# A change to a kernel

A Trainium2 kernel in Tile for eight cores. Each change is traced through the code before it is run; then its result is given, and at the end why.

## The inputs

From the reference program:

~~~python
kernel_name = 'mk_macaron_d1_jaxref_r8_287038'
~~~

The reference program's inputs, by name, type and shape, before any split over the cores:

~~~text
L0_attn_x: bfloat16 [4, 512, 128]
L0_attn_w_qkv: bfloat16 [384, 128]
L0_attn_w_o: bfloat16 [128, 128]
L0_ffn_Wqkv: bfloat16 [6, 128, 3072]
L0_ffn_q_scale: bfloat16 [6, 64]
L0_ffn_k_scale: bfloat16 [6, 64]
L0_ffn_Wo: bfloat16 [6, 1024, 128]
L0_ffn_ln_g: bfloat16 [6, 128]
L0_ffn_ln_b: bfloat16 [6, 128]
L0_ffn_W1: bfloat16 [6, 128, 682]
L0_ffn_b1: bfloat16 [6, 682]
L0_ffn_W2: bfloat16 [6, 341, 128]
L0_ffn_b2: bfloat16 [6, 128]
~~~

## The kernel

This version passes the check below. Parts that the changes do not touch are left out, as marked.

~~~python
import numpy as np
import ml_dtypes
from concourse import bass, mybir
from concourse.libnrt import (
    PhysicalAddress,
    get_dma_mask_from_physical,
    logical_to_physical_core_id,
)
F32 = mybir.dt.float32
BF = mybir.dt.bfloat16
ACT = mybir.ActivationFunctionType
ALU = mybir.AluOpType
AX = mybir.AxisListType
ET = mybir.EngineType
NB = ml_dtypes.bfloat16
DEPTH, HEADS, DH, W = 6, 16, 64, 32
DIN = 341
def input_shard_spec():
    return {}
def _tables():
    c = {}
    half = np.arange(0, DH, 2, dtype=np.float64)
    inv = 1.0 / 10000.0 ** (half / DH)
    t = np.arange(-W, 256, dtype=np.float64)
    fr = np.concatenate([inv, inv])[:, None] * t[None, :]
    base = (half + 0.4 * DH) / (1.4 * DH)
    sc = np.concatenate([base, base])[:, None] ** ((t - 112) / (W // 2))[None, :]
    d2 = lambda a: np.concatenate([a, a], 0).astype(NB)
    c["qc"], c["qs"] = d2(np.cos(fr) * sc), d2(np.sin(fr) * sc)
    c["kc"], c["ks"] = d2(np.cos(fr) / sc), d2(np.sin(fr) / sc)
    R = np.zeros((128, 128), np.float32)
    for b in (0, 64):
        for d in range(32):
            R[b + d + 32, b + d] = -1.0
            R[b + d, b + d + 32] = 1.0
    c["rot"] = R.astype(NB)
    c["eye"] = np.eye(128, dtype=np.float32).astype(NB)
    c["cen"] = (np.eye(128) - 1.0 / 128).astype(NB)
    c["avg"] = np.full((128, 128), 1.0 / 128, np.float32).astype(NB)
    ind = np.zeros((128, 2, 32), np.float32)
    indT = np.zeros((128, 8, 128), np.float32)
    for j in range(8):
        for hp in range(2):
# ... lines 44 to 57 left out
    c["mask"] = m.reshape(128, 512).astype(NB)
    c["mask8"] = np.stack([(m0 if r % 2 == 0 else m).reshape(128, 512) for r in range(8)]).astype(NB)
    par = np.zeros((8, 128, 9), np.float32)
    for r in range(8):
        par[r, :, 0] = r % 2
        par[r, :, 1 + r] = 1.0
# ... lines 64 to 70 stand in the diff
class Plan:
    def __init__(self):
        self.ops = []
# ... lines 74 to 77 left out
    def op(self, eng, dur, fn, r=(), w=(), tab=None, t0=0.0, lag=0.0, after=(), bias=0.0):
        o = Op()
        o.i, o.eng, o.dur, o.fn, o.tab, o.t0, o.lag, o.bias = len(self.ops), eng, dur, fn, tab, t0, lag, bias
        deps = {a.i for a in after if a is not None}
        o.banks_new, o.banks_use = [], []
        for k in r:
            if k in self.lastw:
                deps.add(self.lastw[k])
        for k in w:
            if k in self.lastw:
                deps.add(self.lastw[k])
            deps.update(self.readers.get(k, ()))
        for k in r:
            self.readers.setdefault(k, set()).add(o.i)
        for k in w:
            self.lastw[k] = o.i
            self.readers[k] = set()
        for k in {*r, *w}:
            if k[0] == "#":
                if k not in self.bank_refs:
                    self.bank_refs[k] = 0
                    o.banks_new.append(k)
                self.bank_refs[k] += 1
                o.banks_use.append(k)
        deps.discard(o.i)
        o.deps = deps
        self.ops.append(o)
        return o
    def schedule(self):
        ops = self.ops
        succ = [[] for _ in ops]
        for o in ops:
            for d in o.deps:
                succ[d].append(o.i)
# ... lines 112 to 118 stand in the diff
        free = {e: 0.0 for e in ready}
        bank_free = [0.0] * NBANK
        bank_pool = list(range(NBANK))
        refs = dict(self.bank_refs)
        rel = {}
        tab = None
        left = len(ops)
        order = []
        avail = [o.t0 for o in ops]
        while left:
# ... lines 129 to 150 left out
            if o.tab:
                o.lag = o.lag
                if o.tab != tab:
                    tab = o.tab
# ... lines 155 to 184 left out
def kernel(tc, ins, outs):
    nc = tc.nc
    out = outs[0]
    V, A, G, T = nc.vector, nc.scalar, nc.gpsimd, nc.tensor
    pid = nc.partition_id()
    tabs = {k: nc.inline_tensor(v, name=f"tab_{k}") for k, v in _tables().items()}
    xflat = ins["L0_attn_x"].rearrange("b s d -> (b s) d")
# ... lines 192 to 194 left out
    ):
        def const(name, shape, dt=BF):
            return cp.tile(shape, dt, name=name)
        scratch = {}
        def tmp(name, shape, dt=BF):
            if name not in scratch:
                scratch[name] = cp.tile(shape, dt, name=name)
            return scratch[name]
        banks = [pp.tile([128, 512], F32, name=f"bank{i}") for i in range(NBANK)]
        pl = Plan()
        op = pl.op
# ... lines 206 to 215 stand in the diff
            C[k] = const("c_" + k, [128, n])
            eng.dma_start(out=C[k][:], in_=tabs[k][:, :])
        for k, n in (("eye", 128), ("avg", 128), ("rot", 128)):
            table(nc.scalar, k, n)
        Wq, Wo, W1, W2, Rq, Dq, Rk, Dk, W1g = ([None] * DEPTH for _ in range(9))
        w1i, w2i, wqi, woi = ins["L0_ffn_W1"], ins["L0_ffn_W2"], ins["L0_ffn_Wqkv"], ins["L0_ffn_Wo"]
        for l in range(DEPTH):
            Wq[l] = const(f"wq{l}", [128, 3072])
# ... lines 224 to 230 stand in the diff
            for nm, arr in (("rq", Rq), ("dq", Dq), ("rk", Rk), ("dk", Dk)):
                arr[l] = const(f"{nm}{l}", [128, 128])
        nc.sync.dma_start(out=Wq[0][:, 0:1024], in_=wqi[0, :, 0:1024])
        nc.sync.dma_start(out=Wq[0][:, 1024:2048], in_=wqi[0, :, 1024:2048])
        nc.sync.dma_start(out=Wq[0][:, 2048:3072], in_=wqi[0, :, 2048:3072])
        for k, n in (("qc", 288), ("qs", 288), ("kc", 288), ("ks", 288), ("ind", 64), ("indT", 1024), ("mask", 512), ("cen", 128)):
            table(nc.scalar, k, n)
        mask0 = const("mask0", [128, 512])
        nc.sync.dma_start(out=mask0[:], in_=tabs["mask8"][bass.ds(pid, 1), :, :].rearrange("o p f -> (o p) f"))
        ind = C["ind"][:].rearrange("p (j h) -> p j h", j=2)
        indT = C["indT"][:].rearrange("p (j h) -> p j h", j=8)
        qsc = const("qsc", [128, DEPTH])
        ksc = const("ksc", [128, DEPTH])
        qsf = const("qsf", [128, DEPTH], F32)
        ksf = const("ksf", [128, DEPTH], F32)
        gb = const("gb", [128, DEPTH])
        bb = const("bb", [128, DEPTH])
        gf = const("gf", [128, DEPTH], F32)
        with nc.allow_non_contiguous_dma(reason="small vectors"):
            for hp in range(2):
                nc.gpsimd.dma_start(out=qsc[64 * hp : 64 * hp + 64, :], in_=ins["L0_ffn_q_scale"].rearrange("l d -> d l"))
# ... lines 252 to 263 stand in the diff
            nc.sync.dma_start(out=W1[l][:, 384:725], in_=w1i[l, :, 341:682])
            nc.sync.dma_start(out=W2[l][:, 0:2, :], in_=w2i[l, 0:256, :].rearrange("(j p) d -> p j d", p=128))
            nc.sync.dma_start(out=W2[l][0:85, 2, :], in_=w2i[l, 256:341, :])
            if l < DEPTH - 1:
                nc.sync.dma_start(out=Wq[l + 1][:], in_=wqi[l + 1])
        wmv = const("wmv", [128, 128])
        wmo = const("wmo", [128, 128])
        nc.sync.dma_start(out=wmv[:], in_=ins["L0_attn_w_qkv"][256:384, :])
        nc.sync.dma_start(out=wmo[:], in_=ins["L0_attn_w_o"][:, :])
        ln16 = const("ln16", [128, 1], F32)
        epst = const("epst", [128, 1], F32)
# ... lines 275 to 299 stand in the diff
            V.memset(GT[t][:, :, 0:1], 0.0)
            V.memset(GT[t][:, :, 129:130], 0.0)
            V.memset(VN[t][:, :, 64:65], 1.0)
            V.memset(VS[t][:, :, 64:65], 1.0)
        esum = const("esum", [128, 8], F32)
        every = const("every", [128, 8, 256])
# ... lines 306 to 309 left out
        op(DVE, 70, lambda: V.tensor_copy(gf[:], gb[:]), w=["gf"])
        def prep(l):
            t0 = 0.0 if l == 0 else 16000.0 * l - 8000.0
            for nm, arr, sc_, src in (("rq", Rq, qsf, "rot"), ("dq", Dq, qsf, "eye"), ("rk", Rk, ksf, "rot"), ("dk", Dk, ksf, "eye")):
                def f(arr=arr, sc_=sc_, src=src):
                    if l == 0:
                        V.tensor_scalar(arr[l][:], C[src][:], sc_[:, l : l + 1], None, ALU.mult)
                    else:
                        G.tensor_scalar(arr[l][:], C[src][:], sc_[:, l : l + 1], None, ALU.mult)
# ... lines 319 to 340 stand in the diff
            op(ACTE, 320, lambda: A.activation(lnsq[:, n0:], lnxc[:, n0:], ACT.Square), r=["lnxc"], w=["lnsq"])
            op(PE, 130, lambda: T.matmul(B(f"#lv{u}")[:, 0:n], C["avg"][:], lnsq[:, n0:], start=True, stop=True), r=["lnsq"], w=[f"#lv{u}"])
# ... lines 343 to 359 stand in the diff
                even, odd = (logical_to_physical_core_id(lo + k, arm.node_id_4) for k in range(2))
                return rank, odd, get_dma_mask_from_physical(even, odd)
# ... lines 362 to 468 stand in the diff
                        sv = [B(s)[:].rearrange("p (e j a) -> p e j a", e=2, j=8) for s in S]
                        for hp in range(2):
                            T.matmul(B(S[hp])[:], C["eye"][:], mk[:], start=True, stop=False)
                        for j in range(8):
# ... lines 473 to 480 stand in the diff
                    O = tmp(f"O{t}", [128, 16, 64])
                    rd = tmp(f"rd{t}", [128, 16], F32)
                    parts = ((0, 6), (6, 6), (12, 4))
                    AVb = [f"#av{b}.{u}" for b in range(3)]
                    tps = f"#tp.{u}"
                    def avv(b):
                        n = parts[b][1]
                        return B(AVb[b])[:, 0 : n * 65].rearrange("p (h d) -> p h d", h=n)
                    def f_av():
                        for ph in range(2):
                            for b, (h0, n) in enumerate(parts):
                                for dh in range(n):
                                    h = h0 + dh
                                    for w in ((0, 1) if ph == 0 else (2, 3)):
# ... lines 495 to 501 stand in the diff
                        def f_tp(b=b, h0=h0, n=n):
                            tp = B(tps)[:].bitcast(BF)
                            for j in range(h0 // 2, (h0 + n) // 2):
                                T.transpose(tp[:, 128 * j : 128 * j + 128], O[:, 2 * j : 2 * j + 2, :].rearrange("p h d -> p (h d)"), C["eye"][:])
                        op(PE, n // 2 * 56, f_tp, r=[f"O{t}{b}"], w=[tps])
                    for b, (j0, nj) in enumerate(((0, 6), (6, 2))):
                        op(ACTE, (nj * 128 + 62) / 1.2, lambda j0=j0, nj=nj: A.activation(OT[t][:, j0 : j0 + nj, 1:129], B(tps)[:].bitcast(BF)[:, 128 * j0 : 128 * (j0 + nj)].rearrange("p (j a) -> p j a", j=nj), ACT.Copy), r=[tps], w=[f"OT{t}{b}"])
                    po = f"#po.{u}"
                    def f_wo():
                        for j in range(8):
                            T.matmul(B(po)[0:64, 0:129], Wo[l][:, j, 0:64], OT[t][:, j, 1:130], start=(j == 0), stop=(j == 7))
                            T.matmul(B(po)[64:128, 0:129], Wo[l][:, j, 64:128], OT[t][:, j, 0:129], start=(j == 0), stop=(j == 7))
                    op(PE, 8 * 57, f_wo, r=[f"OT{t}0", f"OT{t}1"], w=[po])
# ... lines 515 to 521 stand in the diff
                    mr = ["xsM.0"] if t == 0 else ["xsM.1", "xsM.b"]
                    s2, rl, xn = tmp(f"s2{t}", [128, 128]), tmp(f"rl{t}", [128, 128], F32), tmp(f"xn{t}", [128, 128])
                    pc, pv = f"#pc.{u}", f"#pvar.{u}"
                    pg, pa = f"#pg.{u}", f"#pa.{u}"
                    op(PE, 56, lambda: T.matmul(B(pc)[:, 0:128], C["cen"][:], xsM[:, c0 : c0 + 128], start=True, stop=True), r=mr, w=[pc])
                    op(ACTE, 158, lambda: A.activation(s2[:], B(pc)[:, 0:128], ACT.Square), r=[pc], w=[f"s2{t}"])
                    op(PE, 56, lambda: T.matmul(B(pv)[:, 0:128], C["avg"][:], s2[:], start=True, stop=True), r=[f"s2{t}"], w=[pv])
                    op(ACTE, 250, lambda: A.activation(rl[:], B(pv)[:, 0:128], ACT.Ln, bias=epst[:]), r=[pv], w=[f"rl{t}"], tab="E")
                    op(ACTE, 200, lambda: A.activation(rl[:], rl[:], ACT.Exp, scale=-0.5), r=[f"rl{t}"], w=[f"rl{t}"], tab="E")
                    op(DVE, 203, lambda: V.tensor_tensor(xn[:], B(pc)[:, 0:128], rl[:], ALU.mult), r=[pc, f"rl{t}"], w=[f"xn{t}"])
# ... lines 532 to 537 left out
                if part == 2:
                    pg, pa = f"#pg.{u}", f"#pa.{u}"
                    ge = tmp(f"ge{t}", [128, 384])
                    op(ACTE, 375, lambda: A.activation(ge[:], B(pg)[:, 0:384], ACT.Gelu), r=[pg], w=[f"ge{t}"], tab="G", after=[gel[(1, i, "#pg")]])
                    op(DVE, 469, lambda: V.tensor_tensor(GT[t][:, :, 1:129], B(pa)[:, 0:384].rearrange("p (m a) -> p m a", m=3), ge[:].rearrange("p (m a) -> p m a", m=3), ALU.mult), r=[pa, f"ge{t}"], w=[f"GT{t}"])
                    py = f"#py.{u}"
                    def f_w2():
                        T.matmul(B(py)[0:64, 0:129], b2[:, l, 0:64], ones[:, 1:130], start=True, stop=False)
                        T.matmul(B(py)[64:128, 0:129], b2[:, l, 64:128], ones[:, 0:129], start=True, stop=False)
                        for m in range(3):
                            T.matmul(B(py)[0:64, 0:129], W2[l][:, m, 0:64], GT[t][:, m, 1:130], start=False, stop=(m == 2))
# ... lines 549 to 558 stand in the diff
                        tile_layer(0, i, part)
                        tile_layer(1, i, part)
# ... lines 561 to 578 stand in the diff
            op(PE, 60, f_wo_t, w=["#woT"], t0=60000)
            op(DVE, 200, lambda: V.tensor_copy(woT[:], B("#woT")[:].bitcast(BF)[:, 0:128]), r=["#woT"], w=["woT"])
            op(PE, 60, lambda: T.matmul(B("#MT")[:, 0:128], wmv[:], woT[:], start=True, stop=True), r=["woT"], w=["#MT"])
            op(DVE, 200, lambda: V.tensor_copy(MT[:], B("#MT")[:, 0:128]), r=["#MT"], w=["MT"])
            def f_gather():
                inc = cc.remote_dma_broadcast_einops(esum[:], part_[:], remote_sem=s_sum, repeat="R p f -> S p (R f)")
                cc.wait_inc(s_sum, inc, acquire=[esum[:]])
            op(POOL, 300, f_gather, r=["part"], w=["esum"], lag=2500)
            op(DVE, 70, lambda: V.tensor_tensor(es2[:], esum[:], par[:, 1:9], ALU.mult), r=["esum"], w=["es2"])
            op(DVE, 70, lambda: V.reduce_sum(ssum[:], es2[:], axis=AX.X), r=["es2"], w=["ssum"])
# ... lines 589 to 596 stand in the diff
            fin, mine = tmp("fin", [128, 256]), tmp("mine", [128, 256])
            unshift(fin, 0, "fin")
            def f_ft():
                for t in range(2):
                    T.transpose(B("#fT")[:].bitcast(BF)[:, 128 * t : 128 * t + 128], fin[:, 128 * t : 128 * t + 128], C["eye"][:])
            op(PE, 120, f_ft, r=["fin"], w=["#fT"])
            op(DVE, 340, lambda: V.tensor_copy(mine[:], B("#fT")[:].bitcast(BF)[:, 0:256]), r=["#fT"], w=["mine"])
            def f_out():
                inc = cc.remote_dma_broadcast_einops(every[:], mine[:], remote_sem=s_out, repeat="R p f -> S p R f")
                cc.wait_inc(s_out, inc, acquire=[every[:]])
# ... lines 607 to 613 stand in the diff
                        A.preload_act_table_set("natural_log_exp_and_others" if cur == "E" else "gelu_and_others")
                    o.fn()
        oflat = out.rearrange("b s d -> (b s) d")
        for q, eng in enumerate((nc.sync, nc.scalar, nc.gpsimd, nc.sync)):
            eng.dma_start(out=oflat[512 * q : 512 * q + 512, :].rearrange("(r t p) d -> p r t d", p=128, t=2),
                          in_=every[:, 2 * q : 2 * q + 2, :].rearrange("p r (t d) -> p r t d", t=2))
~~~

## The check

Each version is built for the chip and then run in the instruction-level simulator with its race detector on. The run must end, and the outputs must be finite and agree with the reference within bounds. A version can fail by a data race, a semaphore race, a deadlock, NaN or inf, wrong values, a read of memory that it has not written, or a refusal by the build. The simulator fills memory that was never written with NaN and refuses most reads of bytes that still belong to an earlier tile. Tile gives a tile its slot at its first write; tiles of one tag take their slots in the order in which the code first writes them, while other ready work may be reordered; a deadlock over slots is found when the kernel is built. The race detector takes semaphore waits and drains, with what follows from them, as order. Queue order serves between TensorE's matmuls and transposes, except in the row-tile case below; on another engine it does not order a compute instruction's write after an earlier compute instruction's read, whatever the distance. It also counts as data races, when nothing orders them, two engines on one PSUM bank and 32-partition quadrant, reads included; two matmuls from different row tiles of one tiling mode into one bank and quadrant; and two Pool instructions in which different Q7 cores both read or both write the same 16 partitions, the cores being counted from each operand's start partition. A wait on an engine's compute instruction covers its earlier compute instructions. Most reads of SBUF or PSUM bytes last written under another tensor's name are refused, padding included.

## Change 1, to the kernel above

~~~diff
--- before.py
+++ after.py
@@ -64,7 +64,8 @@
         par[r, :, 1 + (r ^ 1)] = 1.0
     c["par8"] = par
     return c
-PE, ACTE, DVE, POOL = ET.PE, ET.Activation, ET.DVE, ET.Pool
+PE, ACTE, DVE, POOL, SPE = ET.PE, ET.Activation, ET.DVE, ET.Pool, ET.SP
+COL = 0.53
 NBANK = 8
 class Op:
     __slots__ = ("i", "eng", "dur", "fn", "deps", "tab", "t0", "banks_new", "banks_use", "lag", "prio", "start", "end", "bias", "nsucc")
@@ -112,7 +113,7 @@
         for o in reversed(ops):
             o.prio = o.dur + o.bias + max([ops[k].prio + self.hop(o, ops[k]) for k in succ[o.i]], default=0.0)
         ndep = [len(o.deps) for o in ops]
-        ready = {e: [] for e in (PE, ACTE, DVE, POOL)}
+        ready = {e: [] for e in (PE, ACTE, DVE, POOL, SPE)}
         for o in ops:
             if not ndep[o.i]:
                 ready[o.eng].append(o.i)
@@ -206,10 +207,10 @@
         def B(key):
             return banks[pl.slot[key]]
         xtok = const("xtok", [128, 2, 128])
-        xhal = const("xhal", [33, 128])
+        xhal = const("xhal", [1, 128])
         par = const("par", [128, 9], F32)
         nc.sync.dma_start(out=xtok[:], in_=xflat[bass.ds(pid * 256, 256), :].rearrange("(t p) d -> p t d", p=128))
-        nc.sync.dma_start(out=xhal[:], in_=xflat[bass.ds((pid // 2) * 512 + 223, 33), :])
+        nc.sync.dma_start(out=xhal[:], in_=xflat[bass.ds((pid // 2) * 512 + 255, 1), :])
         nc.sync.dma_start(out=par[:], in_=tabs["par8"][bass.ds(pid, 1), :, :].rearrange("o p f -> (o p) f"))
         C = {}
         def table(eng, k, n):
@@ -224,7 +225,7 @@
             Wo[l] = const(f"wo{l}", [128, 8, 128])
             W1[l] = const(f"w1_{l}", [128, 768])
             W2[l] = const(f"w2_{l}", [128, 3, 128])
-            W1g[l] = const(f"w1g{l}", [128, 768])
+            W1g[l] = W1[l]
             G.memset(W1[l][:, 341:384], 0.0)
             G.memset(W1[l][:, 725:768], 0.0)
             G.memset(W2[l][:, 2, :], 0.0)
@@ -252,12 +253,13 @@
                 nc.gpsimd.dma_start(out=ksc[64 * hp : 64 * hp + 64, :], in_=ins["L0_ffn_k_scale"].rearrange("l d -> d l"))
             nc.sync.dma_start(out=gb[:], in_=ins["L0_ffn_ln_g"].rearrange("l d -> d l"))
             nc.sync.dma_start(out=bb[:], in_=ins["L0_ffn_ln_b"].rearrange("l d -> d l"))
-        b1 = const("b1", [1, DEPTH, 768])
-        b2 = const("b2", [1, DEPTH, 128])
-        G.memset(b1[:], 0.0)
-        nc.sync.dma_start(out=b1[:, :, 0:341], in_=ins["L0_ffn_b1"][:, 0:341].unsqueeze(0))
-        nc.sync.dma_start(out=b1[:, :, 384:725], in_=ins["L0_ffn_b1"][:, 341:682].unsqueeze(0))
-        nc.sync.dma_start(out=b2[:], in_=ins["L0_ffn_b2"][:, :].unsqueeze(0))
+        brow = const("brow", [128, DEPTH, 768])
+        G.memset(brow[:], 0.0)
+        b2 = const("b2", [128, DEPTH, 128])
+        G.memset(b2[:], 0.0)
+        nc.sync.dma_start(out=brow[0:1, :, 0:341], in_=ins["L0_ffn_b1"][:, 0:341].unsqueeze(0))
+        nc.sync.dma_start(out=brow[0:1, :, 384:725], in_=ins["L0_ffn_b1"][:, 341:682].unsqueeze(0))
+        nc.sync.dma_start(out=b2[0:1], in_=ins["L0_ffn_b2"][:, :].unsqueeze(0))
         for l in range(DEPTH):
             nc.sync.dma_start(out=Wo[l][:], in_=woi[l].rearrange("(j p) d -> p j d", p=128))
             nc.sync.dma_start(out=W1[l][:, 0:341], in_=w1i[l, :, 0:341])
@@ -275,25 +277,29 @@
         V.memset(ln16[:], 8.0 * float(np.log(2.0)))
         V.memset(epst[:], 1e-5)
         hs = const("hs", [128, 257], F32)
-        xsA = const("xsA", [128, 289])
+        xsA = const("xsA", [128, 257])
         xsM = const("xsM", [128, 257])
-        xr = const("xr", [128, 289], F32)
+        xr = const("xr", [128, 257], F32)
         OT = [const(f"OT{t}", [128, 8, 130]) for t in range(2)]
         GT = [const(f"GT{t}", [128, 3, 130]) for t in range(2)]
         VN = [const(f"VN{t}", [128, 16, 65]) for t in range(2)]
         VS = [const(f"VS{t}", [128, 16, 65]) for t in range(2)]
-        ones = const("ones", [1, 130])
-        brow = const("brow", [1, DEPTH, 768])
+        ones = const("ones", [128, 130])
         V.memset(ones[:, 1:129], 1.0)
         V.memset(ones[:, 0:1], 0.0)
         V.memset(ones[:, 129:130], 0.0)
         V.memset(hs[:, 0:1], 0.0)
         V.memset(hs[:, 256:257], 0.0)
-        V.memset(xsA[:, 288:289], 0.0)
-        hin = [const(f"hin{i}", [128, 33]) for i in range(11)]
+        V.memset(xsA[:, 256:257], 0.0)
+        hin = [const(f"hin{i}", [128, 1]) for i in range(11)]
+        hK = [const(f"hK{i}", [128, 256]) for i in range(12)]
+        hVt = const("hV", [128, 3, 1040])
+        hV = [hVt[32 * (i % 4) : 32 * (i % 4) + 32, i // 4, :] for i in range(12)]
         hmid = [const(f"hmid{i}", [128, 1]) for i in range(12)]
         for h in hin + hmid:
             V.memset(h[:], 0.0)
+        for h in hK + [hVt]:
+            G.memset(h[:], 0.0)
         for t in range(2):
             V.memset(OT[t][:, :, 0:1], 0.0)
             V.memset(OT[t][:, :, 129:130], 0.0)
@@ -319,22 +325,22 @@
                 op(DVE if l == 0 else POOL, 150 if l == 0 else 400, f, r=["qsf", "ksf"], w=[f"{nm}{l}"], t0=t0 / 2)
             for hf in range(2):
                 bk = f"#bias{l}{hf}"
-                op(PE, 160, lambda hf=hf, bk=bk: T.matmul(B(bk)[0:1, 0:384], bb[:, l : l + 1], W1[l][:, 384 * hf : 384 * hf + 384], start=True, stop=True), w=[bk], t0=t0 + 8000)
-                op(DVE, 460, lambda hf=hf, bk=bk: V.tensor_tensor(brow[:, l, 384 * hf : 384 * hf + 384], B(bk)[0:1, 0:384], b1[:, l, 384 * hf : 384 * hf + 384], ALU.add), r=[bk], w=[f"brow{l}"])
-            op(DVE, 260, lambda: V.tensor_scalar(W1g[l][:], W1[l][:], gf[:, l : l + 1], None, ALU.mult), r=["gf"], w=[f"w1g{l}"], t0=t0 + 8000)
+                op(PE, 200, lambda hf=hf, bk=bk: T.matmul(B(bk)[0:1, 0:384], bb[:, l : l + 1], W1[l][:, 384 * hf : 384 * hf + 384], start=True, stop=True), r=[f"w1raw{l}"], w=[bk], t0=t0 + 8000)
+                op(DVE, 460, lambda hf=hf, bk=bk: V.tensor_tensor(brow[0:1, l, 384 * hf : 384 * hf + 384], B(bk)[0:1, 0:384], brow[0:1, l, 384 * hf : 384 * hf + 384], ALU.add), r=[bk], w=[f"brow{l}"])
+            op(DVE, 260, lambda: V.tensor_scalar(W1g[l][:], W1[l][:], gf[:, l : l + 1], None, ALU.mult), r=["gf"], w=[f"w1g{l}", f"w1raw{l}"], t0=t0 + 8000)
         def xin():
             ps = B("#xT")[:].bitcast(BF)
             for t in range(2):
                 T.transpose(ps[:, 64 + 128 * t : 192 + 128 * t], xtok[:, t, :], C["eye"][:])
-            T.transpose(ps[:, 0:33], xhal[:], C["eye"][0:33, 0:33])
+            T.transpose(ps[:, 0:1], xhal[:], C["eye"][0:1, 0:1])
         op(PE, 200, xin, w=["#xT"])
-        op(DVE, 340, lambda: V.tensor_copy(xr[:, 33:289], B("#xT")[:].bitcast(BF)[:, 64:320]), r=["#xT"], w=["xr"])
-        op(DVE, 100, lambda: V.tensor_scalar(xr[:, 0:33], B("#xT")[:].bitcast(BF)[:, 0:33], par[:, 0:1], None, ALU.mult), r=["#xT"], w=["xr", "xrh"])
+        op(DVE, 340, lambda: V.tensor_copy(xr[:, 1:257], B("#xT")[:].bitcast(BF)[:, 64:320]), r=["#xT"], w=["xr"])
+        op(DVE, 100, lambda: V.tensor_scalar(xr[:, 0:1], B("#xT")[:].bitcast(BF)[:, 0:1], par[:, 0:1], None, ALU.mult), r=["#xT"], w=["xr", "xrh"])
         prep(0)
-        lnxb, lnxc, lnsq, lnr = (tmp(n, [128, 289], d) for n, d in (("lnxb", BF), ("lnxc", F32), ("lnsq", BF), ("lnr", F32)))
+        lnxb, lnxc, lnsq, lnr = (tmp(n, [128, 257], d) for n, d in (("lnxb", BF), ("lnxc", F32), ("lnsq", BF), ("lnr", F32)))
         def boundary_ln(u, own_only=False):
-            n0 = 33 if own_only else 0
-            n = 289 - n0
+            n0 = 1 if own_only else 0
+            n = 257 - n0
             op(DVE, 220, lambda: V.tensor_copy(lnxb[:, n0:], xr[:, n0:]), r=["xr", "xrh"], w=["lnxb"])
             op(PE, 130, lambda: T.matmul(B(f"#lm{u}")[:, 0:n], C["avg"][:], lnxb[:, n0:], start=True, stop=True), r=["lnxb"], w=[f"#lm{u}"])
             op(DVE, 370, lambda: V.tensor_tensor(lnxc[:, n0:], xr[:, n0:], B(f"#lm{u}")[:, 0:n], ALU.subtract), r=["xr", "xrh", f"#lm{u}"], w=["lnxc"])
@@ -343,17 +349,17 @@
             op(ACTE, 400, lambda: A.activation(lnr[:, n0:], B(f"#lv{u}")[:, 0:n], ACT.Ln, bias=epst[:]), r=[f"#lv{u}"], w=["lnr"], tab="E")
             op(ACTE, 320, lambda: A.activation(lnr[:, n0:], lnr[:, n0:], ACT.Exp, scale=-0.5), r=["lnr"], w=["lnr"], tab="E")
         HS = ["hs.0", "hs.1", "hs.b"]
-        XA = ["xsA.h", "xsA.0", "xsA.1", "xsA.b"]
+        XA = ["xsA.0", "xsA.1", "xsA.b"]
         def boundary_write():
             xc, lr = lnxc, lnr
-            op(DVE, 260, lambda: V.tensor_tensor(xsA[0:64, 0:288], xc[0:64, 1:289], lr[0:64, 1:289], ALU.mult), r=["lnxc", "lnr"], w=XA)
-            op(DVE, 260, lambda: V.tensor_tensor(xsA[64:128, 0:289], xc[64:128, 0:289], lr[64:128, 0:289], ALU.mult), r=["lnxc", "lnr"], w=XA)
-            op(POOL, 500, lambda: G.tensor_tensor(hs[0:64, 0:256], xc[0:64, 33:289], lr[0:64, 33:289], ALU.mult), r=["lnxc", "lnr"], w=HS)
-            op(POOL, 500, lambda: G.tensor_tensor(hs[64:128, 1:257], xc[64:128, 33:289], lr[64:128, 33:289], ALU.mult), r=["lnxc", "lnr"], w=HS)
+            op(DVE, 260, lambda: V.tensor_tensor(xsA[0:64, 0:256], xc[0:64, 1:257], lr[0:64, 1:257], ALU.mult), r=["lnxc", "lnr"], w=XA)
+            op(DVE, 260, lambda: V.tensor_tensor(xsA[64:128, 0:257], xc[64:128, 0:257], lr[64:128, 0:257], ALU.mult), r=["lnxc", "lnr"], w=XA)
+            op(POOL, 500, lambda: G.tensor_tensor(hs[0:64, 0:256], xc[0:64, 1:257], lr[0:64, 1:257], ALU.mult), r=["lnxc", "lnr"], w=HS)
+            op(POOL, 500, lambda: G.tensor_tensor(hs[64:128, 1:257], xc[64:128, 1:257], lr[64:128, 1:257], ALU.mult), r=["lnxc", "lnr"], w=HS)
         groups = [list(range(8))]
-        shared = [h[:] for h in hin + hmid] + [esum[:], every[:]]
-        with tc.collective(replica_groups=groups, shared_outs=shared, sems=25) as cc:
-            s_tail, s_mid, (s_sum, s_out) = cc.sems[0:11], cc.sems[11:23], cc.sems[23:25]
+        shared = [h[:] for h in hin + hmid + hK + [hVt]] + [esum[:], every[:]]
+        with tc.collective(replica_groups=groups, shared_outs=shared, sems=37) as cc:
+            s_tail, s_mid, (s_sum, s_out), s_kv = cc.sems[0:11], cc.sems[11:23], cc.sems[23:25], cc.sems[25:37]
             def link(arm):
                 rank = arm.logical % 8
                 lo = arm.logical - arm.logical % 2
@@ -362,107 +368,87 @@
             for arm in tc.SwitchCoreId([ET.Pool], n=128):
                 rank, odd, mask = link(arm)
                 if rank % 2:
-                    for dst, sem in [(h[:], s) for h, s in zip(hin, s_tail)] + [(h[64:128, :], s) for h, s in zip(hmid, s_mid)]:
-                        cc.wait_inc(sem, bin(mask).count("1"), acquire=[dst])
-            def p2p(dst, src, sem):
+                    n = bin(mask).count("1")
+                    for i in range(12):
+                        cc.wait_inc(s_kv[i], 2 * n, acquire=[hK[i][:], hV[i]])
+                        cc.wait_inc(s_mid[i], n, acquire=[hmid[i][64:128, :]])
+                        if i < 11:
+                            cc.wait_inc(s_tail[i], n, acquire=[hin[i][:] if i == 5 else hin[i][64:128, :]])
+            def p2p(sem, *moves):
                 for arm in tc.SwitchCoreId([ET.Pool], n=128):
                     rank, odd, mask = link(arm)
                     if rank % 2 == 0:
                         pa = PhysicalAddress.from_phys(odd, node_id=arm.node_id_4)
-                        cc.remote_dma(dst, src, remote_sem=sem, pid=pa.pnc, routing_id=pa.rid, dma_engine_mask=mask)
+                        for dst, src in moves:
+                            cc.remote_dma(dst, src, remote_sem=sem, pid=pa.pnc, routing_id=pa.rid, dma_engine_mask=mask)
             gel = {}
             def tile_layer(t, i, part):
                 l = i % DEPTH
                 c0 = 128 * t
-                kl = 0 if t == 0 else 32
-                nk = 160 - kl
                 u = f"{t}.{i}"
-                kT, qT = tmp(f"kT{t}", [128, 8, 160]), tmp(f"qT{t}", [128, 8, 128])
-                tl = f"t{t}"
-                xsr = ["xsA.h", "xsA.0"] if t == 0 else ["xsA.1", "xsA.b"]
+                kT = tmp("kT", [128, 288, 8])
+                qT = tmp(f"qT{t}", [128, 8, 128])
+                xk = ["xsA.0"] if t == 0 else ["xsA.1", "xsA.b"]
+                xs = xsA[:, c0 : c0 + 128]
                 if part == 0:
                     if t == 0 and i not in (0, 6):
-                        op(DVE, 70, lambda: V.tensor_copy(xsA[:, 0:32], hin[i - 1][:, 0:32]), w=["xsA.h"])
-                        op(DVE, 60, lambda: V.tensor_copy(xsA[64:128, 32:33], hin[i - 1][64:128, 32:33]), w=["xsA.0"])
-                    jobs = [("q", [0, 1, 2, 3]), ("q", [4, 5, 6, 7])]
-                    jobs += [("k", [0, 1, 2]), ("k", [3, 4, 5]), ("k", [6, 7])] if t == 0 else [("k", [0, 1, 2, 3]), ("k", [4, 5, 6, 7])]
+                        op(DVE, 60, lambda: V.tensor_copy(xsA[64:128, 0:1], hin[i - 1][64:128, :]), w=["xsA.0"])
+                    jobs = [("q", 0), ("k", 0), ("q", 4), ("k", 4)]
+                    tb = slice(32 + c0, 160 + c0)
+                    v3 = lambda ap: ap[:].rearrange("p (a b) -> p a b", a=4)
+                    rr = tmp(f"rr{t}", [128, 256])
+                    ncl = tmp(f"ncl{t}", [128, 256], F32)
                     n2 = f"#n2.{u}"
-                    nmm = {"q": 0, "k": 0}
-                    cnt = {}
-                    for g, (kind, prs) in enumerate(jobs):
-                        n = len(prs)
-                        w = 128 if kind == "q" else nk
-                        N = n * w
-                        xs = xsA[:, 32 + c0 : 160 + c0] if kind == "q" else xsA[:, c0 + kl : c0 + 160]
-                        tb = slice(32 + c0, 160 + c0) if kind == "q" else slice(c0 + kl, c0 + 160)
-                        off = 0 if kind == "q" else 1024
-                        col = 0 if kind == "q" else 128
+                    for g, (kind, j0) in enumerate(jobs):
+                        off = (0 if kind == "q" else 1024) + 128 * j0
                         qb, sq, m1, m2, zb = (tmp(f"{nm}{t}{g}", [128, 512]) for nm in ("qb", "sq", "m1", "m2", "zb"))
-                        pq, zp, rb = f"#pq{g}.{u}", f"#zp{g}.{u}", f"#rb{g}.{u}"
-                        def f_pq(prs=prs, w=w, xs=xs, off=off, pq=pq):
-                            for r, j in enumerate(prs):
-                                T.matmul(B(pq)[:, w * r : w * r + w], Wq[l][:, off + 128 * j : off + 128 * j + 128], xs, start=True, stop=True)
-                        op(PE, n * w / 2.35, f_pq, r=xsr, w=[pq])
-                        op(ACTE, (N + 62) / 1.2, lambda qb=qb, pq=pq, N=N: A.activation(qb[:, 0:N], B(pq)[:, 0:N], ACT.Copy), r=[pq], w=[f"qb{t}{g}"])
-                        op(POOL, N * 2.08 + 30, lambda sq=sq, qb=qb, N=N: G.tensor_tensor(sq[:, 0:N], qb[:, 0:N], qb[:, 0:N], ALU.mult), r=[f"qb{t}{g}"], w=[f"sq{t}{g}"])
-                        v3 = lambda ap, n=n, N=N: ap[:, 0:N].rearrange("p (a b) -> p a b", a=n)
-                        for mm, tbn in ((m1, "c"), (m2, "s")):
-                            nm = f"m{'1' if tbn == 'c' else '2'}{t}{g}"
-                            op(DVE, N / 1.92 + 70, lambda mm=mm, qb=qb, v3=v3, tb=tb, n=n, w=w, key=kind + tbn: V.tensor_tensor(v3(mm), v3(qb), C[key][:, tb].unsqueeze(1).to_broadcast([128, n, w]), ALU.mult), r=[f"qb{t}{g}"], w=[nm])
-                        def f_z(kind=kind, N=N, m1=m1, m2=m2, zp=zp):
+                        pq, zp = f"#pq{g}.{u}", f"#zp{g}.{u}"
+                        def f_pq(off=off, pq=pq):
+                            for r in range(4):
+                                T.matmul(B(pq)[:, 128 * r : 128 * r + 128], Wq[l][:, off + 128 * r : off + 128 * r + 128], xs, start=True, stop=True)
+                        op(PE, 512 * COL, f_pq, r=xk, w=[pq])
+                        op(ACTE, 478, lambda qb=qb, pq=pq: A.activation(qb[:], B(pq)[:], ACT.Copy), r=[pq], w=[f"qb{t}{g}"])
+                        op(POOL, 1107, lambda sq=sq, qb=qb: G.tensor_tensor(sq[:], qb[:], qb[:], ALU.mult), r=[f"qb{t}{g}"], w=[f"sq{t}{g}"])
+                        for mm, tbn, nm in ((m1, "c", "m1"), (m2, "s", "m2")):
+                            op(DVE, 336, lambda mm=mm, qb=qb, key=kind + tbn: V.tensor_tensor(v3(mm), v3(qb), C[key][:, tb].unsqueeze(1).to_broadcast([128, 4, 128]), ALU.mult), r=[f"qb{t}{g}"], w=[f"{nm}{t}{g}"])
+                        def f_z(kind=kind, m1=m1, m2=m2, zp=zp):
                             Dm, Rm = (Dq[l], Rq[l]) if kind == "q" else (Dk[l], Rk[l])
-                            T.matmul(B(zp)[:, 0:N], Dm[:], m1[:, 0:N], start=True, stop=False)
-                            T.matmul(B(zp)[:, 0:N], Rm[:], m2[:, 0:N], start=False, stop=True)
-                        op(PE, 2 * N / 2.37, f_z, r=[f"m1{t}{g}", f"m2{t}{g}", f"d{kind}{l}", f"r{kind}{l}"], w=[zp])
-                        op(ACTE, (N + 62) / 1.2, lambda zb=zb, zp=zp, N=N: A.activation(zb[:, 0:N], B(zp)[:, 0:N], ACT.Copy), r=[zp], w=[f"zb{t}{g}"])
-                    def f_n2(kind):
-                        col = 0 if kind == "q" else 128
-                        w = 128 if kind == "q" else nk
-                        where = {j: (g, r) for g, (kd, prs) in enumerate(jobs) if kd == kind for r, j in enumerate(prs)}
-                        for a in range(2):
+                            T.matmul(B(zp)[:], Dm[:], m1[:], start=True, stop=False)
+                            T.matmul(B(zp)[:], Rm[:], m2[:], start=False, stop=True)
+                        op(PE, 1024 * COL, f_z, r=[f"m1{t}{g}", f"m2{t}{g}", f"d{kind}{l}", f"r{kind}{l}"], w=[zp])
+                        op(ACTE, 478, lambda zb=zb, zp=zp: A.activation(zb[:], B(zp)[:], ACT.Copy), r=[zp], w=[f"zb{t}{g}"])
+                    def f_n2():
+                        for g, (kind, j0) in enumerate(jobs):
                             for q4 in range(4):
-                                j = 4 * a + q4
-                                g, r = where[j]
-                                T.matmul(B(n2)[32 * q4 : 32 * q4 + 32, col : col + w], ind[:, a, :], scratch[f"sq{t}{g}"][:, w * r : w * r + w], start=(a == 0), stop=(a == 1))
-                    rr = tmp(f"rr{t}", [128, 288])
-                    ncl = tmp(f"ncl{t}", [128, 288], F32)
-                    for kind in ("q", "k"):
-                        lo = 0 if kind == "q" else 128
-                        hi = lo + (128 if kind == "q" else nk)
-                        gs = [g for g, (kd, _) in enumerate(jobs) if kd == kind]
-                        n2 = f"#n2{kind}.{u}"
-                        op(PE, 130, lambda kind=kind, n2=n2, lo=lo: f_n2b(kind, n2, lo), r=[f"sq{t}{g}" for g in gs], w=[n2])
-                        def f_n2b(kind, n2, col):
-                            w = 128 if kind == "q" else nk
-                            where = {j: (g, r) for g, (kd, prs) in enumerate(jobs) if kd == kind for r, j in enumerate(prs)}
-                            for a in range(2):
-                                for q4 in range(4):
-                                    g, r = where[4 * a + q4]
-                                    T.matmul(B(n2)[32 * q4 : 32 * q4 + 32, 0:w], ind[:, a, :], scratch[f"sq{t}{g}"][:, w * r : w * r + w], start=(a == 0), stop=(a == 1))
-                        w = hi - lo
-                        op(DVE, 200, lambda n2=n2, lo=lo, hi=hi, w=w: V.tensor_scalar(ncl[:, lo:hi], B(n2)[:, 0:w], 1e-24, None, ALU.max), r=[n2], w=[f"ncl{t}{kind}"])
-                        op(ACTE, 200, lambda lo=lo, hi=hi: A.activation(ncl[:, lo:hi], ncl[:, lo:hi], ACT.Ln, scale=65536.0), r=[f"ncl{t}{kind}"], w=[f"ncl{t}{kind}"], tab="E")
-                        op(ACTE, 290, lambda lo=lo, hi=hi: A.activation(rr[:, lo:hi], ncl[:, lo:hi], ACT.Exp, scale=-0.5, bias=ln16[:]), r=[f"ncl{t}{kind}"], w=[f"rr{t}{kind}"], tab="E")
-                    for g, (kind, prs) in enumerate(jobs):
-                        n = len(prs)
-                        w = 128 if kind == "q" else nk
-                        N = n * w
+                                col = 0 if kind == "q" else 128
+                                T.matmul(B(n2)[32 * q4 : 32 * q4 + 32, col : col + 128], ind[:, j0 // 4, :], scratch[f"sq{t}{g}"][:, 128 * q4 : 128 * q4 + 128], start=(g == 0), stop=(g == 3))
+                    op(PE, 512 * COL + 200, f_n2, r=[f"sq{t}{g}" for g in range(4)], w=[n2])
+                    op(DVE, 333, lambda: V.tensor_scalar(ncl[:], B(n2)[:, 0:256], 1e-24, None, ALU.max), r=[n2], w=[f"ncl{t}"])
+                    op(ACTE, 305, lambda: A.activation(ncl[:], ncl[:], ACT.Ln, scale=65536.0), r=[f"ncl{t}"], w=[f"ncl{t}"], tab="E")
+                    op(ACTE, 398, lambda: A.activation(rr[:], ncl[:], ACT.Exp, scale=-0.5, bias=ln16[:]), r=[f"ncl{t}"], w=[f"rr{t}"], tab="E")
+                    for g, (kind, j0) in enumerate(jobs):
                         lo = 0 if kind == "q" else 128
                         rb = f"#rb{g}.{u}"
                         zb = scratch[f"zb{t}{g}"]
-                        def f_rb(prs=prs, w=w, lo=lo, rb=rb):
-                            for r, j in enumerate(prs):
-                                T.matmul(B(rb)[:, w * r : w * r + w], indT[:, j, :], rr[:, lo : lo + w], start=True, stop=True)
-                        op(PE, N / 2.35, f_rb, r=[f"rr{t}{kind}"], w=[rb])
-                        dst = qT[:, prs[0] : prs[0] + n, :] if kind == "q" else kT[:, prs[0] : prs[0] + n, kl:160]
-                        op(DVE, N / 0.96 + 66, lambda dst=dst, rb=rb, zb=zb, n=n, N=N: V.tensor_tensor(dst, B(rb)[:, 0:N].rearrange("p (a b) -> p a b", a=n), zb[:, 0:N].rearrange("p (a b) -> p a b", a=n), ALU.mult), r=[rb, f"zb{t}{g}"], w=[f"{kind}T{t}"])
-                    if t == 1:
-                        op(POOL, 340, lambda: G.tensor_copy(kT[:, :, 0:32], scratch["kT0"][:, :, 128:160]), r=["kT0"], w=["kT1h"])
-                    for nm, buf, cs, keys in (("VN", VN[t], 32 + c0, ["xsA.0"] if t == 0 else ["xsA.1", "xsA.b"]), ("VS", VS[t], c0, ["xsA.h", "xsA.0"] if t == 0 else ["xsA.0", "xsA.1", "xsA.b"])):
-                        for hf in range(2):
-                            pv = f"#pv{nm}{hf}.{u}"
-                            op(PE, 216, lambda pv=pv, cs=cs, hf=hf: T.matmul(B(pv)[:], xsA[:, cs : cs + 128], Wq[l][:, 2048 + 512 * hf : 2560 + 512 * hf], start=True, stop=True), r=keys, w=[pv])
-                            op(ACTE, 480, lambda buf=buf, hf=hf, pv=pv: A.activation(buf[:, 8 * hf : 8 * hf + 8, 0:64], B(pv)[:].rearrange("p (h d) -> p h d", h=8), ACT.Copy), r=[pv], w=[f"{nm}{t}"])
+                        def f_rb(j0=j0, lo=lo, rb=rb):
+                            for r in range(4):
+                                T.matmul(B(rb)[:, 128 * r : 128 * r + 128], indT[:, j0 + r, :], rr[:, lo : lo + 128], start=True, stop=True)
+                        op(PE, 512 * COL, f_rb, r=[f"rr{t}"], w=[rb])
+                        dst = qT[:, j0 : j0 + 4, :] if kind == "q" else kT[:, 32 + c0 : 160 + c0, j0 : j0 + 4].rearrange("p a j -> p j a")
+                        op(DVE, 602, lambda dst=dst, rb=rb, zb=zb: V.tensor_tensor(dst, v3(B(rb)), v3(zb), ALU.mult), r=[rb, f"zb{t}{g}"], w=[f"qT{t}" if kind == "q" else f"kT.{t}"] + (["kT.b"] if kind == "k" and t == 0 else []))
+                    if t == 0:
+                        op(POOL, 340, lambda: G.tensor_copy(kT[:, 0:32].rearrange("p a j -> p (a j)"), hK[i][:]), w=["kT.h"])
+                    for hf in range(2):
+                        pv = f"#pv{hf}.{u}"
+                        op(PE, 512 * COL, lambda pv=pv, hf=hf: T.matmul(B(pv)[:], xs, Wq[l][:, 2048 + 512 * hf : 2560 + 512 * hf], start=True, stop=True), r=xk, w=[pv])
+                        op(ACTE, 480, lambda hf=hf, pv=pv: A.activation(VN[t][:, 8 * hf : 8 * hf + 8, 0:64], B(pv)[:].rearrange("p (h d) -> p h d", h=8), ACT.Copy), r=[pv], w=[f"VN{t}"])
+                    fl = lambda ap: ap.rearrange("p h d -> p (h d)")
+                    op(SPE, 60, lambda: nc.sync.dma_start(out=fl(VS[t][32:128]), in_=fl(VN[t][0:96])), r=[f"VN{t}"], w=[f"VS{t}"], lag=2200)
+                    if t == 0:
+                        op(SPE, 60, lambda: nc.sync.dma_start(out=fl(VS[0][0:32]), in_=hV[i]), w=["VS0h"], lag=2200)
+                    else:
+                        op(SPE, 60, lambda: nc.sync.dma_start(out=fl(VS[1][0:32]), in_=fl(VN[0][96:128])), r=["VN0"], w=["VS1h"], lag=2200)
+                        op(POOL, 150, lambda: p2p(s_kv[i], (hK[i][:], kT[:, 256:288].rearrange("p a j -> p (a j)")), (hV[i], fl(VN[1][96:128]))), r=["kT.1", "VN1"])
                     S = [f"#S{hp}.{u}" for hp in range(2)]
                     mk = mask0 if t == 0 else C["mask"]
                     def f_s():
@@ -473,8 +459,8 @@
                             for w in range(4):
                                 for hp in range(2):
                                     r0, k0 = 64 * hp, 64 * (w // 2)
-                                    T.matmul(sv[hp][k0 : k0 + 64, w % 2, j, :], kT[r0 : r0 + 64, j, 32 * w : 32 * w + 64], qT[r0 : r0 + 64, j, 32 * w : 32 * w + 32], start=False, stop=(j == 7 and w % 2 == 1))
-                    op(PE, 1300, f_s, r=[f"qT{t}", f"kT{t}"] + (["kT1h"] if t == 1 else []), w=S)
+                                    T.matmul(sv[hp][k0 : k0 + 64, w % 2, j, :], kT[r0 : r0 + 64, c0 + 32 * w : c0 + 32 * w + 64, j], qT[r0 : r0 + 64, j, 32 * w : 32 * w + 32], start=False, stop=(j == 7 and w % 2 == 1))
+                    op(PE, 1300, f_s, r=[f"qT{t}"] + (["kT.h", "kT.0"] if t == 0 else ["kT.b", "kT.1"]), w=S)
                     P = [tmp(f"P{t}{hp}", [128, 2, 8, 32]) for hp in range(2)]
                     for hp in range(2):
                         op(ACTE, 478, lambda hp=hp: A.activation(P[hp][:], B(S[hp])[:].rearrange("p (e j a) -> p e j a", e=2, j=8), ACT.Exp, scale=8.0), r=[S[hp]], w=[f"P{t}{hp}"], tab="E")
@@ -495,7 +481,7 @@
                                         k0 = 64 * (w // 2)
                                         buf = VS[t] if w % 2 == 0 else VN[t]
                                         T.matmul(avv(b)[32 * w : 32 * w + 32, dh, :], P[h % 2][k0 : k0 + 64, w % 2, h // 2, :], buf[k0 : k0 + 64, h, :], start=True, stop=True)
-                    op(PE, 1000, f_av, r=[f"P{t}0", f"P{t}1", f"VN{t}", f"VS{t}"], w=AVb)
+                    op(PE, 1000, f_av, r=[f"P{t}0", f"P{t}1", f"VN{t}", f"VS{t}", f"VS{t}h"], w=AVb)
                     for b, (h0, n) in enumerate(parts):
                         op(DVE, 110, lambda b=b, h0=h0, n=n: V.reciprocal(rd[:, h0 : h0 + n], avv(b)[:, :, 64]), r=[AVb[b]], w=[f"rd{t}{b}"])
                         op(DVE, n * 64 / 0.96 + 66, lambda b=b, h0=h0, n=n: V.tensor_tensor(O[:, h0 : h0 + n, :], avv(b)[:, :, 0:64], rd[:, h0 : h0 + n].unsqueeze(2).to_broadcast([128, n, 64]), ALU.mult), r=[AVb[b], f"rd{t}{b}"], w=[f"O{t}{b}"])
@@ -515,7 +501,7 @@
                     op(DVE, 203, lambda: V.tensor_tensor(xsM[:, c0 : c0 + 129], hs[:, c0 : c0 + 129], B(po)[:, 0:129], ALU.add), r=[po, f"hs.{t}", "hs.b"], w=[f"xsM.{t}", "xsM.b"])
                     op(DVE, 203, lambda: V.tensor_tensor(hs[:, c0 : c0 + 129], hs[:, c0 : c0 + 129], B(po)[:, 0:129], ALU.add), r=[po], w=[f"hs.{t}", "hs.b"])
                     if t == 1:
-                        op(POOL, 150, lambda: p2p(hmid[i][64:128, :], xsM[64:128, 256:257], s_mid[i]), r=["xsM.1"], )
+                        op(POOL, 150, lambda: p2p(s_mid[i], (hmid[i][64:128, :], xsM[64:128, 256:257])), r=["xsM.1"], )
                 if part == 1:
                     if t == 0:
                         op(DVE, 60, lambda: V.tensor_copy(xsM[64:128, 0:1], hmid[i][64:128, :]), w=["xsM.0"])
@@ -549,10 +535,10 @@
                             T.matmul(B(py)[64:128, 0:129], W2[l][:, m, 64:128], GT[t][:, m, 0:129], start=False, stop=(m == 2))
                     op(PE, 4 * 57, f_w2, r=[f"GT{t}"], w=[py])
                     if i not in (5, 11):
-                        op(DVE, 203, lambda: V.tensor_tensor(xsA[:, 32 + c0 : 161 + c0], hs[:, c0 : c0 + 129], B(py)[:, 0:129], ALU.add), r=[py, f"hs.{t}", "hs.b"], w=[f"xsA.{t}", "xsA.b"])
+                        op(DVE, 203, lambda: V.tensor_tensor(xsA[:, c0 : c0 + 129], hs[:, c0 : c0 + 129], B(py)[:, 0:129], ALU.add), r=[py, f"hs.{t}", "hs.b"], w=[f"xsA.{t}", "xsA.b"])
                     op(DVE, 203, lambda: V.tensor_tensor(hs[:, c0 : c0 + 129], hs[:, c0 : c0 + 129], B(py)[:, 0:129], ALU.add), r=[py], w=[f"hs.{t}", "hs.b"])
                     if t == 1 and i not in (5, 11):
-                        op(POOL, 150, lambda: p2p(hin[i][:], xsA[:, 256:289], s_tail[i]), r=["xsA.1"], )
+                        op(POOL, 150, lambda: p2p(s_tail[i], (hin[i][64:128, :], xsA[64:128, 256:257])), r=["xsA.1"], )
             def block(i0):
                 for i in range(i0, i0 + 6):
                     for part in range(3):
@@ -561,18 +547,18 @@
                     if i < 5:
                         prep(i + 1)
             def unshift(dst, lo, key):
-                op(DVE, 340, lambda: V.scalar_tensor_tensor(dst[0:64, lo : lo + 256], hs[0:64, 0:256], 0.5, xr[0:64, 33:289], ALU.mult, ALU.add), r=HS + ["xr"], w=[key])
-                op(DVE, 340, lambda: V.scalar_tensor_tensor(dst[64:128, lo : lo + 256], hs[64:128, 1:257], 0.5, xr[64:128, 33:289], ALU.mult, ALU.add), r=HS + ["xr"], w=[key])
+                op(DVE, 340, lambda: V.scalar_tensor_tensor(dst[0:64, lo : lo + 256], hs[0:64, 0:256], 0.5, xr[0:64, 1:257], ALU.mult, ALU.add), r=HS + ["xr"], w=[key])
+                op(DVE, 340, lambda: V.scalar_tensor_tensor(dst[64:128, lo : lo + 256], hs[64:128, 1:257], 0.5, xr[64:128, 1:257], ALU.mult, ALU.add), r=HS + ["xr"], w=[key])
             boundary_ln("a")
             boundary_write()
             block(0)
-            unshift(xr, 33, "xr")
-            tail = tmp("tail5", [128, 33])
-            op(DVE, 80, lambda: V.tensor_copy(tail[:], xr[:, 256:289]), r=["xr"], w=["tail5"])
-            op(POOL, 150, lambda: p2p(hin[5][:], tail[:], s_tail[5]), r=["tail5"], )
+            unshift(xr, 1, "xr")
+            tail = tmp("tail5", [128, 1])
+            op(DVE, 80, lambda: V.tensor_copy(tail[:], xr[:, 256:257]), r=["xr"], w=["tail5"])
+            op(POOL, 150, lambda: p2p(s_tail[5], (hin[5][:], tail[:])), r=["tail5"], )
             boundary_ln("b", own_only=True)
             ln1, part_, es2, ssum, ssb, ov = (tmp(n, [128, k], d) for n, k, d in (("ln1", 256, F32), ("part", 1, F32), ("es2", 8, F32), ("ssum", 1, F32), ("ssb", 1, BF), ("ov", 1, F32)))
-            op(DVE, 330, lambda: V.tensor_tensor(ln1[:], lnxc[:, 33:289], lnr[:, 33:289], ALU.mult), r=["lnxc", "lnr"], w=["ln1"])
+            op(DVE, 330, lambda: V.tensor_tensor(ln1[:], lnxc[:, 1:257], lnr[:, 1:257], ALU.mult), r=["lnxc", "lnr"], w=["ln1"])
             op(DVE, 330, lambda: V.reduce_sum(part_[:], ln1[:], axis=AX.X), r=["ln1"], w=["part"])
             def f_wo_t():
                 T.transpose(B("#woT")[:].bitcast(BF)[:, 0:128], wmo[:], C["eye"][:])
@@ -589,8 +575,8 @@
             op(DVE, 70, lambda: V.tensor_copy(ssb[:], ssum[:]), r=["ssum"], w=["ssb"])
             op(PE, 60, lambda: T.matmul(B("#mo")[:, 0:1], MT[:], ssb[:], start=True, stop=True), r=["ssb", "MT"], w=["#mo"])
             op(DVE, 70, lambda: V.tensor_copy(ov[:], B("#mo")[:, 0:1]), r=["#mo"], w=["ov"])
-            op(DVE, 200, lambda: V.tensor_scalar(xr[:, 33:289], xr[:, 33:289], ov[:, 0:1], None, ALU.add), r=["ov"], w=["xr"])
-            op(DVE, 80, lambda: V.tensor_scalar(xr[:, 0:33], hin[5][:], ov[:, 0:1], par[:, 0:1], ALU.add, ALU.mult), r=["ov"], w=["xrh"])
+            op(DVE, 200, lambda: V.tensor_scalar(xr[:, 1:257], xr[:, 1:257], ov[:, 0:1], None, ALU.add), r=["ov"], w=["xr"])
+            op(DVE, 80, lambda: V.tensor_scalar(xr[:, 0:1], hin[5][:], ov[:, 0:1], par[:, 0:1], ALU.add, ALU.mult), r=["ov"], w=["xrh"])
             boundary_ln("c")
             boundary_write()
             block(6)
@@ -607,7 +593,7 @@
             op(POOL, 300, f_out, r=["mine"], w=["every"])
             order = pl.schedule()
             cur = None
-            with tc.manual_schedule(engines={PE, ACTE, DVE, POOL}):
+            with tc.manual_schedule(engines={PE, ACTE, DVE, POOL, SPE}):
                 for o in order:
                     if o.tab and o.tab != cur:
                         cur = o.tab
~~~

### Trace

1. The hunks in order.
 - `SPE` and `COL` are added, and `schedule` gets a ready list for SP.
 - `xhal` shrinks from 33 rows to 1, and `W1g[l] = W1[l]`.
 - `b1` goes; `brow`, `b2` and `ones` become 128 partitions.
 - `xsA` and `xr` shrink to 257 columns and `hin` to [128,1]. New are `hK` (12 of [128,256]) and `hVt` [128,3,1040].
 - `xin`, `boundary_ln`, `boundary_write` and `unshift` are re-indexed from 33 to 1.
 - The semaphores go from 25 to 37, and `p2p` takes several moves.
 - `tile_layer` part 0 is rewritten: one `kT` [128,288,8], four jobs of 512 columns, one `n2` bank, the halo K and V sent from the even rank, and `VS` filled by SP DMAs.
 - `f_s`, `f_av`, the sends and the manual schedule follow.

2. `xhal` [1,128] is loaded from row `(pid // 2) * 512 + 255`, the last of the 33 rows taken before. `T.transpose(ps[:, 0:1], xhal[:], C["eye"][0:1, 0:1])` fills one 2-byte column. The Trainium skill's PSUM page says a transpose pairs 2-byte slots and zeroes the partner of an odd last one. That touches slot 1 only, and the tokens start at slot 64. `xr[:, 0:1]` and `xr[:, 1:257]` cover all 257 columns.

3. Does in-place `W1g` scaling spoil the bias matmul? The matmul has `r=[f"w1raw{l}"]`, and the scaling writes `w1raw{l}`, so `deps.update(self.readers...)` puts both bias matmuls first. `prep(i + 1)` runs only for `i < 5`, so `block(6)` does not scale again. This closes.

4. `brow` is zeroed on all partitions by `G.memset(brow[:], 0.0)`, and row 0 gets b1 by DMA. The DVE add then reads and writes `brow[0:1, ...]` at the same addresses. Rows 1 to 127 stay zero, so full-depth products with `ones` add nothing from them. `b2` is treated alike. The consumer of `brow` is in left-out lines.

5. `boundary_write`: `xsA[0:64, 0:256]` takes columns 1 to 256 and `xsA[64:128, 0:257]` takes 0 to 256. `xsA[:, 256:257]` was memset, so column 256 of the lower half is defined. Operand pairs start at partitions 0/0 and 64/64. The add in part 2, `xsA[:, c0 : c0 + 129]`, ends at 257 for t=1. In bounds.

6. The `n2` group: jobs are g=0 (q,0), 1 (k,0), 2 (q,4), 3 (k,4), with `start=(g == 0)`. For each quadrant, g=0 clears the bits of the bank in that quadrant and writes columns 0 to 127. g=1 finds clear bits in columns 128 to 255 and overwrites; g=2 and g=3 add. Each quadrant is a different column tile with the same rows. The sums are right.

7. The order over `kT`. t=0 writes columns 32:160 under `kT.0` and `kT.b`; t=1 writes 160:288 under `kT.1`; the halo 0:32 is `kT.h`. t=0 scores reach column 32*3+64=160; t=1 scores run from 128 to 288. Their reads are `kT.h, kT.0` and `kT.b, kT.1`. Next layer's t=0 write waits for t=1's readers of `kT.b`. Complete. The stationary slice has step 8 along the row, with partitions from dim 0.

8. `VS`: rows 32:128 come from `VN[t][0:96]`, and rows 0:32 from `hV[i]` or `VN[0][96:128]`. Each carries the ones column, since all 65 entries are copied. `f_av` reads `VS{t}` and `VS{t}h`. `VN0` is read by the t=1 copy under its key. On even ranks `hVt` is zero and `mask0` is meant for those keys.

9. Semaphores: `p2p(s_kv[i], ...)` makes two remote DMAs, each worth n, and `cc.wait_inc(s_kv[i], 2 * n, ...)` asks for both. An intermediate count cannot meet 2n. The indices run 0–10, 11–22, 23–24, 25–36, which is 37. Even ranks only send and odd ranks only receive here, so no cycle is added by these. How the builder places the waits is not printed, and nothing further is claimed.

10. Space: `W1g` (9,216 bytes), `b1` (9,216) and ten 1 KiB group buffers less two jobs' worth go. `hK` adds 6,144 and `hVt` 6,240. The total falls.

11. Do the transferred keys hold what the receiver would have computed? Before, the odd rank made its own halo keys with `tb = slice(c0 + kl, c0 + 160)`. For t=0 that covers table columns 0 to 31, and from `t = np.arange(-W, 256)` those are positions -32 to -1. Now the sender computes them at `tb = slice(32 + c0, 160 + c0)` with c0=128. Its last 32 tokens use columns 256 to 287, which are positions 224 to 255. Then `kT[:, 256:288]` goes into `hK[i]`, and `G.tensor_copy(kT[:, 0:32]..., hK[i][:])` puts it in the halo unchanged.

12. Is there a shift by 256 elsewhere? `table` loads `tabs[k][:, :]`, the same on every core, with no use of `pid`; of the tables only `mask0` and `par` depend on the rank. The odd rank's queries use positions 0 to 31. The printed lines have no re-rotation and no rescale. The rotation is therefore off by 256 positions.

13. The size of the error. Query scale is `base ** ((t-112)/16)` and key scale is its inverse, so a product carries `base ** ((tq - tk)/16)`. For token 0 against the previous token the exponent should be 1/16. Now it is (0-255)/16, about -15.9. `base` starts at 25.6/89.6 = 0.286, giving roughly e^(1.25*15.9), about 4e8, for the first dimension pair; others fall towards 1. q and k are normalised (the factor 2^8 / sqrt(65536 n)), so a component product near 1/64 becomes millions.

14. Where it goes: `A.activation(P[hp][:], ..., ACT.Exp, scale=8.0)`. Scores of either sign appear over 16 heads and many query–key pairs. Any positive one of this size overflows to inf in `P`. The odd rank uses the `m` mask, whose lines are left out, but the halo would not be sent if it were all masked. `f_av` then has an infinite denominator, `V.reciprocal` gives 0, and inf times 0 is NaN in `O`. First met at i=0, t=0 on odd ranks.

15. Weighing: the buffer order, the banks and the counts close on the printed lines. The halo keys carry the sender's positions, which is certain on every schedule. With the exponential scale the damage should be non-finite before it is merely wrong. The forecast is inf/NaN, with wrong values as the near alternative.

Verdict before the run: it produces NaN or inf (chance of passing: 6 in 100).

### Result

The version produced NaN or inf.

~~~text
concourse.bass_interp.WorkerFailure: Worker process crashed during simulation: 4 (exit code 1), 8 (exit code 1)
Worker 4 raised bass_rust.NonfiniteError: dt.float32@bank2_109_set:[[512, 128], [1, 512]]_acted has 2119 nonfinite elements, 3.23333740234375%
(The other workers' errors are in this exception's `raised`, and on stderr.)
~~~

## Trying a fix

Steps 11 to 14 found this. Worker 4's 2119 nonfinite elements are 3.23% of a 128 by 512 bank; halo scores on odd ranks fill 32 rows by 256 columns of `#S`, likely this bank. Rank-dependent tables on one common scale make sender keys and receiver queries agree.

~~~diff
--- before.py
+++ after.py
@@ -23,8 +23,9 @@
     inv = 1.0 / 10000.0 ** (half / DH)
     t = np.arange(-W, 256, dtype=np.float64)
-    fr = np.concatenate([inv, inv])[:, None] * t[None, :]
+    tg = t + 256 * (np.arange(8) % 2)[:, None, None]
+    fr = np.concatenate([inv, inv])[:, None] * tg
     base = (half + 0.4 * DH) / (1.4 * DH)
-    sc = np.concatenate([base, base])[:, None] ** ((t - 112) / (W // 2))[None, :]
-    d2 = lambda a: np.concatenate([a, a], 0).astype(NB)
+    sc = np.concatenate([base, base])[:, None] ** ((tg - 240) / (W // 2))
+    d2 = lambda a: np.concatenate([a, a], -2).astype(NB)
     c["qc"], c["qs"] = d2(np.cos(fr) * sc), d2(np.sin(fr) * sc)
     c["kc"], c["ks"] = d2(np.cos(fr) / sc), d2(np.sin(fr) / sc)
@@ -235,5 +236,8 @@
         nc.sync.dma_start(out=Wq[0][:, 1024:2048], in_=wqi[0, :, 1024:2048])
         nc.sync.dma_start(out=Wq[0][:, 2048:3072], in_=wqi[0, :, 2048:3072])
-        for k, n in (("qc", 288), ("qs", 288), ("kc", 288), ("ks", 288), ("ind", 64), ("indT", 1024), ("mask", 512), ("cen", 128)):
+        for k in ("qc", "qs", "kc", "ks"):
+            C[k] = const("c_" + k, [128, 288])
+            nc.sync.dma_start(out=C[k][:], in_=tabs[k][bass.ds(pid, 1), :, :].rearrange("o p f -> (o p) f"))
+        for k, n in (("ind", 64), ("indT", 1024), ("mask", 512), ("cen", 128)):
             table(nc.scalar, k, n)
         mask0 = const("mask0", [128, 512])
~~~

Odd ranks take positions 256 to 511 and even ranks 0 to 255, so sent keys at 224 to 255 differ from the receiver's queries by their true distance. The centre 240 is common, and scales up to about 2e9 fit bf16. SBUF space and semaphore counts stay; the tables load with the `mask8` indexing. The risk left is a later race or wrong value that the non-finite stop hid. Chance of passing: 77 in 100.

The patched version deadlocked.

~~~text
concourse.bass_interp.DeadlockException: Deadlock detected!
 Core 3 deadlocked waiting for Sem132 (collective_31_88), sem=0 is_ge 32 in instruction I-33172
 Core 3 deadlocked waiting for Sem132 (collective_31_88), sem=0 is_ge 32 in instruction I-33175
 Co
~~~

### A second try, on top of the first

The first fault is gone: no non-finite value is reported, and a deadlock it hid now shows. The cut message says core 3 waits for 32 on a semaphore at 0; `collective_31` is likely `cc.sems[31]`, `s_kv[6]`, and 32 is `2 * n` with n = 16. The change's copies from `hK[i]` on Pool and `hV[i]` on SP name only their written keys. At i=6 they are free once layer 5's t=0 readers finish, so they can stand in the in-order queues ahead of layer 5's t=1 work or `f_gather`. Core 3 then never sends `part`; its even peer waits for `esum` before layer 6 and never sends. The copy on Pool must follow the gather, and the one on SP layer 5's t=1 copies; both can be placed behind the gather. Reading `ov` supplies that, and adds no dependency in block 0, where `ov` has no writer yet.

~~~diff
--- before.py
+++ after.py
@@ -442,5 +442,5 @@
                         op(DVE, 602, lambda dst=dst, rb=rb, zb=zb: V.tensor_tensor(dst, v3(B(rb)), v3(zb), ALU.mult), r=[rb, f"zb{t}{g}"], w=[f"qT{t}" if kind == "q" else f"kT.{t}"] + (["kT.b"] if kind == "k" and t == 0 else []))
                     if t == 0:
-                        op(POOL, 340, lambda: G.tensor_copy(kT[:, 0:32].rearrange("p a j -> p (a j)"), hK[i][:]), w=["kT.h"])
+                        op(POOL, 340, lambda: G.tensor_copy(kT[:, 0:32].rearrange("p a j -> p (a j)"), hK[i][:]), r=["ov"], w=["kT.h"])
                     for hf in range(2):
                         pv = f"#pv{hf}.{u}"
@@ -450,5 +450,5 @@
                     op(SPE, 60, lambda: nc.sync.dma_start(out=fl(VS[t][32:128]), in_=fl(VN[t][0:96])), r=[f"VN{t}"], w=[f"VS{t}"], lag=2200)
                     if t == 0:
-                        op(SPE, 60, lambda: nc.sync.dma_start(out=fl(VS[0][0:32]), in_=hV[i]), w=["VS0h"], lag=2200)
+                        op(SPE, 60, lambda: nc.sync.dma_start(out=fl(VS[0][0:32]), in_=hV[i]), r=["ov"], w=["VS0h"], lag=2200)
                     else:
                         op(SPE, 60, lambda: nc.sync.dma_start(out=fl(VS[1][0:32]), in_=fl(VN[0][96:128])), r=["VN0"], w=["VS1h"], lag=2200)
~~~

`ov` depends on `esum`, so in the plan both copies come after the gather: Pool's queue has the gather send ahead of its copy and SP's queue has layer 5's copies ahead of its own, so every core can issue its gather send and the even sender can proceed. Within a block even ranks need nothing from odd ones, so later waits form no cycle. No space or count changes. The shifted order may expose a race or a value error in block 6, which has not yet been seen to finish. Chance of passing: 79 in 100.

The patched version passed the check.

The pass confirms both repairs together: global positions end the non-finite values, and `r=["ov"]` puts both halo copies behind the gather in the plan, so the patch cures the deadlock. The first try called `#S` the likely bank, but by step 13 the scores reach only millions, which fp32 holds. Non-finite values first arise when `Exp` overflows into `P`, so the report is likely of that `Exp`, whose input is the 128 by 512 bank `#S`. No run tested the copy on Pool or the one on SP alone, and the patched version was not run on a chip. At layer 6 the copies could already follow `esum`, which the gather's operation writes; `ov` orders them slightly later than the cure needs. The change otherwise stands. The queue order rests on left-out parts of `schedule`.

## Why change 1 failed

Sent keys and receiving queries must take positions from one origin; this rule comes from the code. The old kernel was safe because each core made its halo keys itself, from columns 0 to 31 of its own table.

A second rule comes from in-order queues: a wait for a peer's data must not stand ahead of work which that peer needs before it sends. The old kernel read no peer data at layer 6's start, and its read of `hin[5]` named `ov`.

On a chip the same position arithmetic gives wrong attention weights, so a chip is harmed too.

The trace in hindsight. Steps 11 to 14 decided the first result. Step 14's point about the `m` mask rested on left-out lines.

Step 9, "so no cycle is added by these", is false: the gather makes even ranks wait for odd ones, and the halo waits at layer 6 closed a cycle through it. The first run stopped before that could show.

Step 8, "Each carries the ones column", is false on even ranks: `hVt` is memset to 0.0 and receives nothing there, so `VS[0][0:32]` gets 0 in entry 64. The patched version passes with this.

Step 10, "ten 1 KiB group buffers less two jobs' worth", is false: jobs fall from 5 + 4 to 4 + 4, so five buffers of 1 KiB go. The total still falls.

Step 4's consumer of `brow` rested on unseen parts.

To carry over. When a change sends rotated or position-scaled keys to another core instead of recomputing them, check that sender and receiver take positions from one origin, and work out the scale for one neighbouring pair across the boundary. Then check that no queue can reach the wait for them ahead of work that the sender itself needs, such as a gather between two blocks.
